# A change to a kernel

A Trainium2 kernel in Tile. Each change is traced through the code before it is run; then its result is given, and at the end why.

## The inputs

The reference program's inputs, by name, type and shape:

~~~text
L0_attn_x: float32 [4, 1024, 256]
L0_attn_w_qkv: float32 [768, 256]
L0_attn_w_proj: float32 [256, 256]
L0_attn_b_proj: float32 [256]
L0_attn_q_gamma: float32 [16]
L0_attn_q_beta: float32 [16]
L0_attn_k_gamma: float32 [16]
L0_attn_k_beta: float32 [16]
L0_ffn_w_gate: int32 [768, 256]
L0_ffn_w_up: int32 [768, 256]
L0_ffn_w_down: int32 [256, 768]
L1_attn_w_qkv: float32 [256, 768]
L1_attn_w_out: float32 [256, 256]
L1_attn_head_scales: float32 [8]
L1_ffn_norm_weight: float32 [256]
L1_ffn_router_weight: float32 [16, 256]
L1_ffn_router_bias: float32 [16]
L1_ffn_fc1_weight: float32 [12, 1024, 256]
L1_ffn_fc1_bias: float32 [12, 1024]
L1_ffn_fc2_weight: float32 [12, 256, 1024]
L1_ffn_fc2_bias: float32 [12, 256]
L1_ffn_constant_vectors: float32 [2, 256]
~~~

## The kernel

This version passes the check below. Parts that the changes do not touch are left out, as marked.

~~~python
from contextlib import ExitStack
import numpy as np
import concourse.bass as bass
import concourse.tile as tile
from concourse import mybir
from concourse._compat import with_exitstack
from concourse.masks import make_identity
F32 = mybir.dt.float32
BF16 = mybir.dt.bfloat16
I32 = mybir.dt.int32
AF = mybir.ActivationFunctionType
ALU = mybir.AluOpType
# ... lines 13 to 15 left out
P = 128
B, S, C = 4, 1024, 256
N = B * S
NT = N // P
# ... lines 20 to 24 left out
ECH = CAP // P
# ... lines 26 to 29 left out
def postln_layers_kernel(ctx: ExitStack, tc: tile.TileContext, a: dict, out: bass.AP):
# ... lines 31 to 56 left out
    before = const.tile([P, P], F32, name="before")
# ... lines 58 to 67 left out
    tok_i = const.tile([P, NT], I32, name="tok_i")
    nc.gpsimd.iota(tok_i, pattern=[[P, NT]], base=0, channel_multiplier=1)
    none_f = const.tile([P, 2, NT], F32, name="none_f")
# ... lines 71 to 82 left out
    def inv_std(work, var, n, name, rs=None):
        if rs is None:
            rs = work.tile([P, n], F32, tag="rstd", bufs=4, name=f"rs_{name}")
        nc.gpsimd.tensor_scalar(rs, var, 1e-5, None, ALU.add)
        nc.gpsimd.tensor_tensor(rs, rs, neg_half.to_broadcast([P, n]), ALU.pow)
        return rs
    def normalise(x, mean, rs):
        nc.vector.tensor_scalar(x, x, mean, rs, ALU.subtract, ALU.mult)
    with ExitStack() as main:
# ... lines 92 to 110 left out
        def flush():
            while due:
# ... lines 113 to 321 left out
        class Maxima:
# ... lines 323 to 359 left out
            def rotate(self, n=None):
                while n is None or n > 0:
# ... lines 362 to 407 left out
                    self.av = ps_av.tile([P, 512], F32, tag="av", name=f"av0_{self.b}_{self.g}_{qb}")
# ... lines 409 to 443 left out
        def add_residual(b, t, ps, name):
            if t % 2 == 0:
                mvs[b] = act.tile([P, 2, 2], F32, tag="mv", bufs=4, name=f"mv_{name}_{b}_{t}")
            x, mv = xs[b, t], mvs[b]
# ... lines 448 to 450 left out
            nc.vector.bn_aggr(mv[:, t % 2], st)
            if t % 2:
                key = (b, t // 2)
                def root():
                    rs = inv_std(act, mv[:, :, 1], 2, f"{name}_{b}_{t}")
                    if name == "a1":
# ... lines 457 to 459 left out
                        nc.gpsimd.tensor_tensor(rr, rs, rs, ALU.mult)
                        nc.gpsimd.tensor_tensor(rr, rr, mv[:, :, 1], ALU.mult)
                        inv_std(act, rr, 2, f"rms_{b}_{t}", rr)
                    def rows():
                        for i in range(2):
                            normalise(xs[b, t - 1 + i], mv[:, i, 0:1], rs[:, i : i + 1])
# ... lines 466 to 514 left out
        def ffn0(b):
# ... lines 516 to 518 left out
            def gate_up(j, f, big):
# ... lines 520 to 522 left out
                for i, w in enumerate((wg, wu)):
# ... lines 524 to 583 left out
        def dispatch(b, big, part=None):
# ... lines 585 to 597 left out
            def choose(k):
                assert (b, (first + n) // 2 - 1) in routed
                lg = logits()
                if k == 0:
                    t = late_tile(b, [P, 2, ROW], F32, "xn", 10, f"oh_{name}").rearrange("p i d -> p (i d)")
                    for i, key in enumerate((("oh", 0), ("oh", 1), "both", "cum")):
# ... lines 604 to 627 left out
                nc.vector.tensor_scalar(v["at"], ei, float(CAP), float(NSLOT), ALU.mult, ALU.add)
                nc.vector.tensor_tensor(v["at"], v["at"], none, ALU.subtract)
# ... lines 630 to 638 left out
            def slots():
                pk, keep, w = v["pk"], v["keep"], v["w"]
                none = none_f[:, :, rows]
                for k, scr in enumerate((logits(), v["cum"])):
# ... lines 643 to 647 left out
                nc.vector.tensor_tensor(pk, pk, v["at"], ALU.add)
# ... lines 649 to 660 left out
            def shares():
                v["we"] = we = act.tile([P, n, 3], F32, tag="v_we", bufs=3, name=f"we_{name}")
                wo = v["oh", 1][:, :, 1:4]
                for k, t in enumerate((we, wo)):
# ... lines 665 to 721 left out
        must = mybir.DependencyInfo(mybir.DependencyClass.Sync, mybir.DependencyReason.DATA)
        def load_rows(e, dm):
            n = ECH if e else 1
            for c in range(0, ECH, n):
# ... lines 726 to 805 left out
        class Attend1:
# ... lines 807 to 842 left out
            def values(self, i):
# ... lines 844 to 847 left out
                        ps_av.tile([P, 512], F32, tag="av", name=f"av1_{self.b}_{self.g}_{qb}"),
                        ps_m.tile([P, 512], F32, tag="m", name=f"dn1_{self.b}_{self.g}_{qb}"),
                    )
                for k, av in enumerate(self.av):
# ... lines 852 to 876 left out
        def first_units(b):
            oq0[b] = act.tile([P, TB, C], F32, tag="oq", bufs=2, name=f"oq0_{b}")
            last = None
            for g in range(G0):
# ... lines 881 to 883 left out
                for i in range(16):
                    for hp in range(2):
                        then = []
                        for j in range(2):
                            if mx is not None:
                                then += [at.head(i, 2 * hp + j), mx.head(i, 2 * (1 - hp) + j)]
                            elif hp == 0:
# ... lines 891 to 893 left out
                        if hp == 0:
                            if i > 0:
                                at.values(i - 1)
                            elif last is not None:
                                last.values(15)
                            if i == 3:
                                groups[n].turn(0, 1, name="a")
                            if i == 5 and last is not None:
                                last.unload(1)
# ... lines 903 to 918 left out
                last = at
            last.values(15)
            def end(big):
                last.unload(1, big)
            ends[b] = end
        def second_units(b):
# ... lines 925 to 932 left out
            last, to_turn = None, []
            for n in many:
# ... lines 935 to 948 left out
                if last is not None:
                    at[last[0]].values(last[1])
                last = sc
                for g, h in turns:
                    mx[g].turn(h)
                while todo:
# ... lines 955 to 957 left out
            at[last[0]].values(last[1])
        def weave(units, n, pieces, big, mid=(), at=0, side=(), side_at=0, rate=1):
            mid, side = list(mid), list(side)
            done, total = 0, len(pieces) + len(mid)
            for u, _ in enumerate(units):
# ... lines 963 to 971 left out
                while left and (done < total * (u + 1) // n):
# ... lines 973 to 980 left out
        def straight(pieces):
            for k, piece in enumerate(pieces):
# ... lines 983 to 1052 left out
        def empty_slots(e):
            if e < 0:
                empty["z"] = z = act.tile([P, ECH, ROW], F32, tag="hT", bufs=1, name="empty")
                nc.gpsimd.memset(z, 0.0)
                none = act.tile([P, ECH], I32, tag="v_none", bufs=1, name="none")
                nc.gpsimd.iota(none, pattern=[[P, ECH]], base=N, channel_multiplier=1)
                nc.gpsimd.tensor_copy(z[:, :, ROW - 1].bitcast(I32), none)
            elif e < EM:
# ... lines 1061 to 1070 left out
        for k, i in enumerate((0, 2, 4, 6, 1, 3, 5, 7, *range(8, 16))):
# ... lines 1072 to 1150 left out
        weave(second_units(2), 29, first_end(3) + ffn0(3), True)
        out2, (tu2, lo2) = out_project1(2), route(2)
        proj, out3, (tu, lo) = project1(3), out_project1(3), route(3)
        straight(proj[:4] + out2[:1] + proj[4:8] + out2[1:2])
        steps2, rows2, ends2, sends2, sums2 = dispatch(2, True)
        steps3, rows3, ends3, sends3, sums3 = dispatch(3, True, 0)
        plan = [
            [out2[2], proj[8]],
            [out2[3], proj[9]],
            [proj[10], proj[11]],
            [proj[12], tu2[0]],
            [proj[13], proj[14]],
            [proj[15], lo2[0]],
            [tu2[1]],
            [lo2[1]],
            [tu2[2]],
            [lo2[2]],
            [tu2[3]],
            [lo2[3]],
        ]
        plan = [[lambda p=p: p(True) for p in ps] for ps in plan] + [[] for _ in range(17)]
        plan[12] += steps2[:1]
        plan[13] += steps2[1:2]
        plan[14] += steps2[2:3] + steps2[4:5]
        plan[15] += steps2[3:4] + steps2[5:6] + rows2[:1]
        plan[16] += steps2[6:7] + rows2[1:3]
        plan[17] += steps2[7:8] + ends2 + sums2[:1] + rows2[3:4]
        plan[18] += rows2[4:6]
        plan[19] += rows2[6:8]
        for u, step in enumerate(sends2):
            plan[18 + u].append(step)
        for u, step in enumerate(sums2[1:]):
            plan[20 + u // 3].append(step)
        for u, p in ((16, out3[0]), (17, out3[1]), (19, tu[0]), (20, lo[0]), (20, tu[1]), (21, lo[1])):
            plan[u].append(lambda p=p: p(True))
        plan[22] += steps3[:1]
        plan[23] += steps3[1:2]
        plan[24] += steps3[2:3] + steps3[4:5]
        plan[25] += steps3[3:4] + steps3[5:6] + rows3[:1]
        plan[26] += steps3[6:7] + rows3[1:3]
        plan[27] += steps3[7:8] + ends3 + sums3[:1] + rows3[3:]
        plan[28] += sends3[:1]
        for u, _ in enumerate(second_units(3)):
            tick()
            for fn in plan[u]:
                fn()
        for _ in range(3):
            tick()
        out3[2](True)
        tick()
        out3[3](True)
        tick()
        tu[2](True)
        tick()
        lo[2](True)
        tu[3](True)
        lo[3](True)
        assert not due
        steps, rows, ends_, sends, sums = dispatch(3, True, 1)
        for step in sends3[1:] + steps[:5] + rows[:1] + steps[5:] + ends_ + rows[1:] + sends:
            step()
        nc.scalar.activation(spacer2, ones[:, 0:1], AF.Gelu)
        dm0 = tail.tile([P, ECH, ROW], F32, name="dm0")
        load_rows(0, dm0)
        for step in sums3[1:] + sums:
            step()
    ps_big = ctx.enter_context(tc.tile_pool(name="ps_ph", bufs=2, space=PSUM))
    ps_av = ctx.enter_context(tc.tile_pool(name="ps_py", bufs=2, space=PSUM))
    ps_m = ctx.enter_context(tc.tile_pool(name="ps_pt", bufs=2, space=PSUM))
    mo = ctx.enter_context(tc.tile_pool(name="mo", bufs=1))
    GRP = 4
    stored, normed = [], []
    def load_result(t0):
        x = mo.tile([P, GRP, C], F32, tag="xo", bufs=NT // GRP, name=f"xo_{t0}")
        ins = nc.sync.dma_start(x, acc_rows[:, t0 : t0 + GRP, :])
        for other in added[EM - 2]:
            tc.add_manual_dep(ins.ins, other.name, must, reason="the experts' rows")
        return x
    def moments(x, mv, name):
        st = mo.tile([P, 6], F32, tag="bnst", bufs=4, name=f"st_o_{name}")
# ... lines 1231 to 1241 stand in the diff
    def finish():
        x, mv, rs, sh, t0 = normed.pop(0)
        for t in range(GRP):
            if t == GRP - 1:
                normalise(x[:, t], mv[:, t, 0:1], rs[:, t : t + 1])
            else:
                nc.scalar.activation(x[:, t], x[:, t], AF.Identity, bias=sh[:, t : t + 1], scale=rs[:, t : t + 1])
        to = out[t0 * P : (t0 + GRP) * P, :].rearrange("(t p) d -> p t d", p=P)
        stored.append(nc.sync.dma_start(to, x).ins)
    def fill_empty(e, dm):
        one = mo.tile([P, ROW], F32, tag="one", bufs=1, name=f"one_{e}")
        ins = nc.sync.dma_start(one, disp_d[e * CAP, :].partition_broadcast(P))
        for other in sent:
            tc.add_manual_dep(ins.ins, other.name, must, reason="rows of all tokens")
        to, gap, away = [mo.tile([P, ECH], F32, tag=n, bufs=1, name=f"{n}_{e}") for n in ("to", "gap", "away")]
        first = mo.tile([P, 1], F32, tag="first", bufs=1, name=f"first_{e}")
        to_i = mo.tile([P, ECH], I32, tag="to_i", bufs=2, name=f"to_i_{e}")
        nc.vector.tensor_copy(first, one[:, C + 3 : C + 4].bitcast(I32))
        nc.vector.tensor_scalar(first, first, float(N - 1), None, ALU.min)
        nc.vector.tensor_copy(to, dm[:, :, C + 3].bitcast(I32))
        nc.vector.tensor_scalar(gap, to, float(N), None, ALU.is_ge)
        for c in range(ECH):
            nc.vector.scalar_tensor_tensor(
                dm[:, c, : C + 3], one[:, : C + 3], gap[:, c : c + 1], dm[:, c, : C + 3], ALU.mult, ALU.add
            )
        nc.vector.tensor_scalar(away, to, first, -1.0, ALU.subtract, ALU.mult)
        nc.vector.tensor_tensor(away, away, gap, ALU.mult)
        nc.vector.tensor_tensor(to_i, to, away, ALU.add)
        return to_i
    added = [[]]
    rows, dmTs, ws = {0: dm0}, {}, {}
    def turn_rows(e):
        dm = rows[e]
        pool, tag = (mo, dict(tag="dmT", bufs=2)) if e else (tail, {})
        dmTs[e] = dmT = pool.tile([P, 2, CAP], F32, name=f"dmT_{e}", **tag)
        ws[e] = w = mo.tile([P, ECH], F32, tag="w", bufs=2, name=f"w_{e}")
        nc.vector.scalar_tensor_tensor(w, dm[:, :, C], float(e - EM), dm[:, :, C + 1], ALU.is_equal, ALU.mult)
        nc.vector.tensor_tensor(w, w, dm[:, :, C + 2], ALU.add)
        for c in range(2):
            transpose_to(
                dmT[:, c, :].rearrange("p (n q) -> p n q", n=ECH),
                lambda i: dm[:, i, c * P : (c + 1) * P],
                ps_m,
                f"ptd_{e}_{c}",
                nc.scalar.copy,
            )
    placed = []
    def place(e, c):
        nc.gpsimd.memset(spacer, 0.0)
        ins = nc.gpsimd.indirect_dma_start(
            out=out,
            out_offset=bass.IndirectOffsetOnAxis(ap=to_is[e][:, c : c + 1], axis=0),
            in_=xls[e][:, c, :],
            in_offset=None,
        )
        for other in stored + placed[-1:]:
            tc.add_manual_dep(ins.ins, other.name, must, reason="the rows' last form")
        placed.append(ins.ins)
    to_is, xls = {}, {}
    turn_rows(0)
    for e in range(EM):
        last = e == EM - 1
        near = e >= EM - 2
        f1, f2 = loaded[e]
        dm, dmT = rows[e], dmTs[e]
        hT = mo.tile([P, FF1 // P, CAP], F32, tag="hTm", bufs=2, name=f"hTm_{e}")
        if near:
            xls[e] = mo.tile([P, ECH, C], F32, tag="xl", bufs=2, name=f"xl_{e}")
            for c in range(ECH):
                ins = nc.gpsimd.indirect_dma_start(
                    out=xls[e][:, c, :],
                    out_offset=None,
                    in_=acc_d,
                    in_offset=bass.IndirectOffsetOnAxis(ap=to_is[e][:, c : c + 1], axis=0),
# ... lines 1316 to 1321 stand in the diff
            ph = ps_big.tile([P, S], F32, tag="big", name=f"ph_{e}_{f}")
            for i in range(2):
                for c in range(2):
                    nc.tensor.matmul(
                        ph[:, i * CAP : (i + 1) * CAP],
                        f1[:, c, (f + i) * P : (f + i + 1) * P],
                        dmT[:, c, :],
                        start=c == 0,
                        stop=c == 1,
                    )
            for i in range(2):
                nc.scalar.activation(
                    hT[:, f + i, :], ph[:, i * CAP : (i + 1) * CAP], AF.Gelu, bias=b1[:, e, f + i : f + i + 1]
                )
            if f == 0 and not last:
                if 0 < e:
                    loaded.append(load_expert(e + 1, nc.scalar))
                rows[e + 1] = mo.tile([P, ECH, ROW], F32, tag="dm", bufs=2, name=f"dm_{e + 1}")
                load_rows(e + 1, rows[e + 1])
# ... lines 1341 to 1351 stand in the diff
            if c == ECH - 1 and not last:
                turn_rows(e + 1)
            py = ps_av.tile([P, 512], F32, tag="av", name=f"py_{e}_{c}")
            for f in range(FF1 // P):
                nc.tensor.matmul(py[:, :C], hT[:, f, c * P : (c + 1) * P], f2[:, f, :], start=f == 0, stop=f == FF1 // P - 1)
            w = ws[e][:, c : c + 1]
            nc.vector.tensor_tensor(yo[:, c, :], py[:, :C], b2[:, e, :], ALU.add)
            if not last:
                nc.vector.tensor_scalar_mul(yo[:, c, :], yo[:, c, :], w)
                nc.gpsimd.memset(spacer, 0.0)
                ins = nc.gpsimd.indirect_dma_start(
                    out=acc_d,
                    out_offset=bass.IndirectOffsetOnAxis(ap=dm[:, c, C + 3 : C + 4].bitcast(I32), axis=0),
                    in_=yo[:, c, :],
                    in_offset=None,
                    compute_op=ALU.add,
                )
                for other in added[e + 1]:
                    tc.declare_no_dep(ins.ins, other, reason="different rows")
                for other in added[e] if e else based:
                    tc.add_manual_dep(ins.ins, other.name, must, reason="the same rows")
                added[e + 1].append(ins.ins)
            if near:
                x = xls[e][:, c, :]
                if last:
                    nc.vector.scalar_tensor_tensor(x, yo[:, c, :], w, x, ALU.mult, ALU.add)
                else:
                    nc.vector.tensor_tensor(x, yo[:, c, :], x, ALU.add)
                mv = mo.tile([P, 2], F32, tag="mvl", bufs=2, name=f"mvl_{e}_{c}")
                moments(x, mv, f"{e}_{c}")
                rs = inv_std(mo, mv[:, 1:2], 1, f"l_{e}_{c}")
# ... lines 1383 to 1391 stand in the diff
    x = np.asarray(i["L0_attn_x"]).reshape(N, C)
    half = D0 // 2
    inv_freq = f(1.0) / np.power(f(10000.0), np.arange(half, dtype=f) / f(half))
    ang = np.outer(np.arange(S, dtype=f), inv_freq).astype(f)
    cos, sin = np.cos(ang).astype(f), np.sin(ang).astype(f)
    dirs = np.array([[(h >> 2 & 1) * 2 - 1, (h >> 1 & 1) * 2 - 1, (h & 1) * 2 - 1] for h in range(H1)], f)
    dirs = (dirs / np.sqrt(f(3.0))).astype(f)
    w1 = np.asarray(i["L1_attn_w_qkv"])
    w0 = np.asarray(i["L0_attn_w_qkv"]).T
    w0 = np.concatenate([w0[:, k : k + C // 2] for k in (0, C, C // 2, C + C // 2)] + [w0[:, 2 * C :]], 1)
    arrays = {
        "x": x,
        "xT": x.T,
        "w0qkv": w0,
        "w0p": np.asarray(i["L0_attn_w_proj"]).T,
        "b0p": np.asarray(i["L0_attn_b_proj"]),
        "gamma": np.concatenate([np.asarray(i["L0_attn_q_gamma"]), np.asarray(i["L0_attn_k_gamma"])]),
        "beta": np.concatenate([np.asarray(i["L0_attn_q_beta"]), np.asarray(i["L0_attn_k_beta"])]),
        "cos": np.concatenate([cos, cos], 1),
        "sin": np.concatenate([-sin, sin], 1),
        "wg": np.asarray(i["L0_ffn_w_gate"]).T,
        "wu": np.asarray(i["L0_ffn_w_up"]).T,
        "wd": np.asarray(i["L0_ffn_w_down"]).T,
        "w1q": w1[:, :C],
        "w1k": w1[:, C : 2 * C],
        "w1v": w1[:, 2 * C :],
        "w1o": np.asarray(i["L1_attn_w_out"]),
        "hs": np.asarray(i["L1_attn_head_scales"]),
        "dirs": dirs.reshape(-1),
        "nw": np.asarray(i["L1_ffn_norm_weight"]),
        "nwc": np.asarray(i["L1_ffn_norm_weight"]).reshape(2, P).T,
        "wr": np.asarray(i["L1_ffn_router_weight"]).T,
        "rb": np.asarray(i["L1_ffn_router_bias"]),
        "fc1": np.asarray(i["L1_ffn_fc1_weight"]).transpose(0, 2, 1),
        "b1": np.asarray(i["L1_ffn_fc1_bias"]).reshape(EM, FF1 // P, P).transpose(2, 0, 1).reshape(P, -1),
        "fc2": np.asarray(i["L1_ffn_fc2_weight"]).transpose(0, 2, 1),
        "b2": np.asarray(i["L1_ffn_fc2_bias"]).reshape(-1),
        "cv": np.asarray(i["L1_ffn_constant_vectors"]).reshape(-1),
    }
    return {k: np.ascontiguousarray(v) for k, v in arrays.items()}
def kernel(**inputs):
    import concourse.bacc as bacc
    from concourse.bass_utils import run_bass_kernel_spmd
    nc = bacc.Bacc("TRN2", target_bir_lowering=False, num_devices=1)
    arrays = _arrays(inputs)
    aps = {
        k: nc.dram_tensor(f"in_{k}", v.shape, mybir.dt.from_np(v.dtype), kind="ExternalInput").ap()
        for k, v in arrays.items()
    }
    out = nc.dram_tensor("out_0", (N, C), F32, kind="ExternalOutput").ap()
    with tile.TileContext(nc) as tc:
        postln_layers_kernel(tc, aps, out)
    r = run_bass_kernel_spmd(nc, [{f"in_{k}": v for k, v in arrays.items()}], core_ids=[0])
    return r.results[0]["out_0"].reshape(B, S, C)
~~~

## The check

Each version is built for the chip and then run in the instruction-level simulator with its race detector on. The run must end, and the outputs must be finite and agree with the reference within bounds. A version can fail by a data race, a semaphore race, a deadlock, NaN or inf, wrong values, a read of memory that it has not written, or a refusal by the build. The simulator fills memory that was never written with NaN and refuses most reads of bytes that still belong to an earlier tile. Tile gives a tile its slot at its first write; tiles of one tag take their slots in the order in which the code first writes them, while other ready work may be reordered; a deadlock over slots is found when the kernel is built.

## Change 1, to the kernel above

~~~diff
--- before.py
+++ after.py
@@ -1231,11 +1231,12 @@
         nc.vector.bn_stats(st, x)
         nc.vector.bn_aggr(mv, st)
     def statistics(x, t0):
-        mv = mo.tile([P, GRP, 2], F32, tag="mvo", bufs=4, name=f"mvo_{t0}")
+        mv = mo.tile([P, GRP, 2], F32, tag="mvo", bufs=NT // GRP, name=f"mvo_{t0}")
         for t in range(GRP):
             moments(x[:, t], mv[:, t], t0 + t)
-        rs = inv_std(mo, mv[:, :, 1], GRP, f"o_{t0}")
-        sh = mo.tile([P, GRP], F32, tag="sho", bufs=4, name=f"sho_{t0}")
+        rs = mo.tile([P, GRP], F32, tag="rso", bufs=NT // GRP, name=f"rs_o_{t0}")
+        inv_std(mo, mv[:, :, 1], GRP, f"o_{t0}", rs)
+        sh = mo.tile([P, GRP], F32, tag="sho", bufs=NT // GRP, name=f"sho_{t0}")
         nc.gpsimd.tensor_scalar(sh, mv[:, :, 0], -1.0, None, ALU.mult)
         nc.gpsimd.tensor_tensor(sh, sh, rs, ALU.mult)
         normed.append((x, mv, rs, sh, t0))
@@ -1316,6 +1317,9 @@
                 )
                 for other in added[e]:
                     tc.add_manual_dep(ins.ins, other.name, must, reason="the same rows")
+        if last:
+            for c in range(ECH):
+                place(e - 1, c)
         if near and not last:
             xo = [load_result(t0) for t0 in range(0, NT, GRP)]
         for f in range(0, FF1 // P, 2):
@@ -1341,11 +1345,10 @@
         if e >= EM - 3 and not last:
             to_is[e + 1] = fill_empty(e + 1, rows[e + 1])
         if near and not last:
-            for k, x in enumerate(xo):
-                statistics(x, k * GRP)
+            for k in range(5):
+                statistics(xo[k], k * GRP)
                 if k:
                     finish()
-            finish()
         yo = mo.tile([P, ECH, C], F32, tag="yo", bufs=2, name=f"yo_{e}")
         added.append([])
         for c in range(ECH):
@@ -1383,9 +1386,10 @@
                 normalise(x, mv[:, 0:1], rs)
                 if last:
                     place(e, c)
-        if near and not last:
-            for c in range(ECH):
-                place(e, c)
+                elif c < 3:
+                    statistics(xo[5 + c], (5 + c) * GRP)
+        while normed:
+            finish()
     ordered.close()
 def _arrays(i):
     f = np.float32
~~~

### Trace

1. The diff, hunk by hunk.
 - Hunk 1 (`statistics`): tags `mvo` and `sho` go from 4 to `NT // GRP` slots. `rs` gets a tile of its own under new tag `rso`, `[P, GRP]`, and is passed to `inv_std`.
 - Hunk 2: on the last expert, `place(e - 1, c)` is issued after the `xls[e]` gathers.
 - Hunk 3: `statistics` covers only `xo[0..4]` before the `c` loop, with `finish()` at k = 1..4. The trailing `finish()` goes.
 - Hunk 4: the old place loop of expert EM-2 goes. `statistics(xo[5 + c])` runs in that expert's `c` loop for c < 3, and `while normed: finish()` ends each expert.

2. Constants. B*S = 4096, so N = 4096, NT = 32, GRP = 4 and NT // GRP = 8. `xo` has eight slots and eight tiles, t0 = 0, 4, ..., 28. The line that sets CAP is left out. The printed use is `ph = ps_big.tile([P, S], F32, ...)` with slices `i * CAP : (i + 1) * CAP` for i = 0, 1. S = 1024 fp32 is two 2 KiB banks. CAP = 512 fills them exactly and gives ECH = 4. CAP = 384 would make slice 384..768 cross a bank, which the Trainium skill's PSUM page forbids for one matmul. CAP = 256 would also be legal but would leave half of each `ph` unused. The printed lines do not exclude it, so ECH = 4 is a strong reading, not a proof.

3. Is every row group still normalised and stored? Expert EM-2: k = 0 appends group 0. k = 1 appends group 1 and finishes group 0. k = 4 appends group 4 and finishes group 3. After the loop, `normed` holds group 4 and `stored` has 4 entries. In the `c` loop, c = 0 appends group 5 (t0 = 20), c = 1 group 6 (24), c = 2 group 7 (28), and c = 3 nothing. `while normed` then pops 4, 5, 6, 7, so `stored` has 8 entries. With ECH = 4 none is lost. The `elif` pairs with `if last:` inside `if near:`, so it runs only on expert EM-2, where `xo` was assigned. On other experts `normed` is empty and the while loop does nothing.

4. Could more unfinished groups run out of slots? At most four are pending (4, 5, 6, 7), and each holds `x`, `mv`, `rs` and `sh`. `mvo`, `rso` and `sho` have eight slots for eight tiles, so none is ever reused. The new tag matters here: `moments` and `inv_std(mo, mv[:, 1:2], 1, ...)` are interleaved in the `c` loop, and under the old `rstd` tag with 4 slots the pending groups would have shared a ring with the expert rows. Group 4's `rs` comes first, then row rs 0, group 5, row 1, group 6 and so on. A fifth allocation would wait for group 4's `finish()`, which comes later in the code. The separate `rso` removes that wait.

5. Other rings in the interleaving. `rstd` in `mo` now serves only the `l_` values, each read by `normalise(x, mv[:, 0:1], rs)` in the same trip. `mvl` (2 slots) has the same life. `bnst` (4 slots) is written by `bn_stats` and read by the next `bn_aggr`, so the four `st` tiles per group recycle behind reads already issued. No slot waits on a later instruction.

6. `inv_std` with a passed tile: `if rs is None` is skipped. `nc.gpsimd.tensor_scalar(rs, var, 1e-5, ...)` is the first write, and the `pow` then reads and writes `rs`. Shapes are `[P, 4]` on both sides, with `neg_half.to_broadcast([P, n])` at n = 4. All operands are SBUF fp32, legal for GpSimd. The return value is dropped, but `rs` names the same tile. `sh`, the activation scale and `normalise` all read that written tile.

7. Space: `mvo` grows by 4 × 32 bytes. `sho` grows by four small slots and `rso` adds eight small ones. This is a few hundred bytes per partition even when padded. The pool total cannot be formed from the printed lines.

8. Do the moved places still read live tiles? `xls[EM-2]` and `xls[EM-1]` are the only `xl` tiles, with bufs = 2, so the last expert's gathers do not take the slot of `xls[EM-2]`. `to_i` has two slots. `fill_empty` runs at e = EM-3 and EM-2, making exactly `to_is[EM-2]` and `to_is[EM-1]`. `to_is[e - 1]` therefore survives. `xls[e - 1][:, c, :]` was normalised in the previous expert's loop, and Tile tracks that write against the DMA's read.

9. Could a place overtake the store of the same `out` rows? GpSimd and SP DMAs have no order between them, and the Trainium skill's DMA page says only a completion wait orders dependent ones. `place` loops over `stored + placed[-1:]` with Sync dependencies. At the moved call all eight stores are in `stored`, because the while loop closed expert EM-2 first. Had the places stayed before the while loop, groups 4 to 7 would be missing from the list. They did not.

10. Could expert EM-2's rows land over expert EM-1's? The last expert calls `place(e, c)` inside its `c` loop, after the four moved calls. `placed[-1:]` makes each wait for its predecessor's completion, so the chain is EM-2 c = 0..3, then EM-1 c = 0..3. A token in both experts ends with the EM-1 form. That form was gathered from `acc_d` after `added[e]`, whose dependency loop stands just above the insertion.

11. Does moving `statistics` alter what `xo` holds? `load_result` is still called for all eight groups before expert EM-2's adds into `acc_d`, and each has its own slot. A late statistic reads SBUF, not `acc_d`. The order of SP loads against the accumulating DMAs is as it was.

12. Is there a wait cycle? The moved places wait for stores. The stores wait for the vector and scalar work of `finish()`, which waits for the GpSimd `inv_std` and `sh` issued in expert EM-2, earlier in code than the places. The last expert's gathers, now ahead of the places, wait for `added[EM-1]`, which needs only `yo` from expert EM-2. No place is needed by any of these. Each place keeps its own `memset(spacer, 0.0)`. What `ordered` does is left out, but program order itself contains no backward wait.

13. Weighing. No printed line gives a race, a lost group or a slot cycle. The riskiest new access is the moved scatter into `out` against the late stores of groups 4 to 7. It is closed by `while normed: finish()` before the next expert together with `for other in stored + placed[-1:]`. The remaining doubt is ECH, which must be at least 3, and unseen space. The forecast is a pass.

Verdict before the run: it passes the check (chance of passing: 88 in 100).

### Result

The version passed the check. It also gave the right result on a Trainium2 chip.

## Why change 1 passed

A near version deadlocked:

~~~text
DeadlockException: Deadlock detected!
Tile rs_l_10_3_19717 (needed by I-19718, InstTensorScalarPtr from kernel.py::86) is waiting for a slot of tag 'rstd' of pool 'mo' (bufs=4); all of that tag's slots are held by rs_o_16_19540, rs_o_20_19589, rs_o_24_19632, rs_o_28_19675.
Tile py_11_2_19846 (needed by I-19847, InstMatmult from kernel.py::1358) is waiting for a slot of tag 'av' of pool 'ps_py' (bufs=2); all of that tag's slots are held by py_11_0_19800, py_11_1_19823.
If the tiles on a line above must be live at the same time, raise bufs= for their tag or give some of them another tag.
  line 1445, in kernel: with tile.TileContext(nc) as tc:
~~~

From that version to this one:

~~~diff
--- before.py
+++ after.py
@@ -1232,9 +1232,10 @@
         nc.vector.bn_aggr(mv, st)
     def statistics(x, t0):
-        mv = mo.tile([P, GRP, 2], F32, tag="mvo", bufs=4, name=f"mvo_{t0}")
+        mv = mo.tile([P, GRP, 2], F32, tag="mvo", bufs=NT // GRP, name=f"mvo_{t0}")
         for t in range(GRP):
             moments(x[:, t], mv[:, t], t0 + t)
-        rs = inv_std(mo, mv[:, :, 1], GRP, f"o_{t0}")
-        sh = mo.tile([P, GRP], F32, tag="sho", bufs=4, name=f"sho_{t0}")
+        rs = mo.tile([P, GRP], F32, tag="rso", bufs=NT // GRP, name=f"rs_o_{t0}")
+        inv_std(mo, mv[:, :, 1], GRP, f"o_{t0}", rs)
+        sh = mo.tile([P, GRP], F32, tag="sho", bufs=NT // GRP, name=f"sho_{t0}")
         nc.gpsimd.tensor_scalar(sh, mv[:, :, 0], -1.0, None, ALU.mult)
         nc.gpsimd.tensor_tensor(sh, sh, rs, ALU.mult)
~~~

The tightest place is the `c` loop of expert EM-2, which the names in the message number 10. After hunk 3, group 4 (`t0` = 16) is still unfinished. `statistics(xo[5 + c], (5 + c) * GRP)` then adds groups 5, 6 and 7, and all four wait for `while normed: finish()` after the loop.

In the near version `rs = inv_std(mo, ...)` took these values from `rstd` of pool `mo`, with 4 slots. The message lists exactly `rs_o_16`, `rs_o_20`, `rs_o_24` and `rs_o_28` as holders, with `rs_l_10_3` waiting. Only `finish()` reads the four values for the last time, and the code places it after the row value of c = 3. Tiles of a tag are first written in code order, and in that version nothing freed a slot for `rs_l_10_3`.

Here `tag="rso", bufs=NT // GRP` gives the groups eight slots for eight tiles, so `rstd` carries only the short-lived row values of the printed `mo` calls. The message's second line, `py_11_2`, is likely a consequence.

The scatter side holds too. All eight stores are in `stored` before the moved `place(e - 1, c)`, which waits on `stored + placed[-1:]`. The message names only `rstd` in `mo`. The four pending groups would also just fit four slots of `mvo` and `sho`, so `rso` is the decisive line.

The trace in hindsight. The forecast was right, and step 4 decided it by naming the `rstd` sharing.

Step 4, "A fifth allocation would wait for group 4's `finish()`", is false. Counted from `rs_o_16`, the fifth is `rs_o_24`, which held a slot because the row values are released. The one that waited is the eighth, `rs_l_10_3`.

Step 12, "which needs only `yo` from expert EM-2", is false. Those adds also wait on `for other in added[e] if e else based`. The waits still point backward.

Step 2 inferred ECH with the line that sets CAP left out. `rs_l_10_3` shows c = 3 exists, and two CAP slices in `[P, S]` cap ECH at 4, so it is 4. Step 7's unseen pool total and step 12's unseen `ordered` are settled only as far as this version building and running right on the chip.

To carry over. When a change postpones the last read of tiles while shorter-lived tiles of the same tag are still allocated, count the postponed holders against `bufs` at each later first write, or give them a tag of their own with a slot for each.
